# A change to a kernel

A Trainium2 kernel in raw Bass. Each change is traced through the code before it is run; then its result is given, and at the end why.

## The inputs

From the reference program:

~~~python
kernel_name = 'mk_conv_attn_hybrid_d4_conv_nchw512_r4_ca5826'
~~~

The reference program's inputs, by name, type and shape:

~~~text
x: float32 [4, 128, 16, 32]
L0_conv_w_qkv: float32 [128, 384]
L0_conv_b_qkv: float32 [384]
L0_conv_w_out: float32 [128, 128]
L0_conv_b_out: float32 [128]
L0_conv_gamma1: float32 [128]
L0_conv_beta1: float32 [128]
L0_conv_gamma2: float32 [128]
L0_conv_beta2: float32 [128]
L1_conv_Wq: float32 [192, 128]
L1_conv_Wk: float32 [192, 128]
L1_conv_Wv: float32 [128, 128]
L1_conv_Wout: float32 [128, 128]
L1_conv_bout: float32 [128]
L2_attn_in_proj_weight: float32 [384, 128]
L2_attn_in_proj_bias: float32 [384]
L2_attn_out_weight: float32 [128, 128]
L2_attn_out_bias: float32 [128]
L2_ffn_W1: float32 [512, 128]
L2_ffn_b1: float32 [512]
L2_ffn_W2: float32 [512, 512]
L2_ffn_b2: float32 [512]
L2_ffn_W3: float32 [128, 512]
L2_ffn_b3: float32 [128]
L3_attn_Wq: float32 [128, 128]
L3_attn_Wk: float32 [128, 128]
L3_attn_Wv: float32 [128, 128]
L3_attn_Wff1: float32 [128, 128]
L3_attn_bff1: float32 [128]
L3_attn_Wff2: float32 [128, 128]
L3_attn_bff2: float32 [128]
L3_ffn_gate_w: float32 [8, 128]
L3_ffn_base_w1: float32 [8, 256, 128]
L3_ffn_spline_w1: float32 [8, 256, 128, 8]
L3_ffn_scaler_w1: float32 [8, 256, 128]
L3_ffn_base_w2: float32 [8, 256, 128]
L3_ffn_spline_w2: float32 [8, 256, 128, 8]
L3_ffn_scaler_w2: float32 [8, 256, 128]
L3_ffn_base_w3: float32 [8, 128, 256]
L3_ffn_spline_w3: float32 [8, 128, 256, 8]
L3_ffn_scaler_w3: float32 [8, 128, 256]
~~~

## The kernel

This version passes the check below. Parts that the changes do not touch are left out, as marked.

~~~python
from contextlib import ExitStack
import numpy as np
import concourse.bass as bass
from concourse import mybir
F32 = mybir.dt.float32
BF16 = mybir.dt.bfloat16
F16 = mybir.dt.float16
ALU = mybir.AluOpType
ACT = mybir.ActivationFunctionType
AX = mybir.AxisListType
B = 4
C = 128
# ... lines 13 to 20 left out
NE = 8
FF = 256
NB = 8
NF = NB + 1
# ... lines 25 to 37 left out
class Signals:
    def __init__(self, nc, stage):
        self.nc, self.stage, self.sem, self.per, self.n = nc, stage, {}, {}, {}
# ... lines 41 to 44 left out
    def up(self, ins, name, by=1):
        ins.then_inc(self.sem[name], by)
        self.n[name] += by
    def seq(self, eng, ins, name, i=None):
        self.up(ins, name)
        self.wait(eng, name, self.n[name], i)
    def wait(self, eng, name, n, i=None):
        if i is None:
            if n > 0:
                eng.wait_ge(self.sem[name], n)
        elif self.per[name]:
            eng.wait_ge(self.sem[name], i * self.per[name] + n)
# ... lines 57 to 59 left out
def layer_norm_pe(pe, sg, ones, src, sq, mean_ps, var_ps, k, i, src_sig, src_n):
    sg.wait(pe, src_sig, src_n, i)
    sg.up(pe.matmul(mean_ps, ones, src, start=True, stop=True), "ln_mean")
    sg.wait(pe, "ln_sq", k, i)
    sg.up(pe.matmul(var_ps, ones, sq, start=True, stop=True), "ln_var")
# ... lines 65 to 68 left out
    sg.up(act.activation(sd, var_ps, ACT.Sqrt, bias=eps), "ln_sd")
def layer_norm_dve(dve, sg, src, xc, sd, mean_ps, dst, k, i, gamma=None, beta=None):
    sg.wait(dve, "ln_mean", k, i)
    sg.seq(dve, dve.tensor_tensor(xc, src, mean_ps, ALU.subtract), "ln_cent", i)
    sg.wait(dve, "ln_sd", k, i)
    sg.seq(dve, dve.reciprocal(sd, sd), "dve_step", i)
    if gamma is None:
        sg.seq(dve, dve.tensor_tensor(dst, xc, sd, ALU.mult), "ln_out", i)
    else:
        sg.seq(dve, dve.tensor_tensor(xc, xc, sd, ALU.mult), "dve_step", i)
        sg.seq(dve, dve.tensor_scalar(dst, xc, gamma, beta, ALU.mult, ALU.add), "ln_out", i)
def inverse_root_act(act, sg, sd, var_ps, eps, var_sig, n, done):
    sg.wait(act, var_sig, n)
    sg.up(act.activation(sd, var_ps, ACT.Sqrt, bias=eps), done)
def global_attention(nc, t):
    UNITS, TASKS = HEADS * QT, 2 * B
    GROUPS = 4
    with ExitStack() as ctx:
# ... lines 87 to 90 left out
        sg = Signals(nc, "global")
        sg.add(ga_loads=0, ga_loads_sp=0, x_load=0, preset=0, zeros=0, zero_rows=0, ew_load=0, ew_scaled=0, ew_store=0,
# ... lines 93 to 104 left out
        rr, oT, on = sb("rr", [P, S]), sb("oT", [P, S]), sb("on", [P, S])
# ... lines 106 to 113 left out
        raw = ExpertWeights(sb, 0)
# ... lines 115 to 118 left out
        a = t.dram
# ... lines 120 to 139 left out
        def _(sp):
            for b in range(B):
                sg.up(sp.dma_start(xb[b][:], x_dram[b]), "x_load", 16)
            for dst, src in loads[0::2]:
                sg.up(sp.dma_start(dst, src), "ga_loads_sp", 16)
        @block.gpsimd
        def _(pool):
            for dst, src in loads[1::2]:
                sg.up(pool.dma_start(dst, src), "ga_loads", 16)
# ... lines 149 to 155 left out
            raw.load(pool, a, NE - 1, sg, "ew_load")
# ... lines 157 to 161 left out
            raw.store(pool, t, NE - 1, sg, "ew_store")
            sg.wait(pool, "ew_store", 16 * ExpertWeights.STORES)
# ... lines 164 to 319 left out
        def _(act):
# ... lines 321 to 330 left out
            def projected(n, name, dst, p):
                l, k = layer(n), 0 if name == "qm" else 2
                if name == "qm":
# ... lines 334 to 337 left out
                    sg.up(act.activation(dst[n % 2][p][:], pM[:], ACT.Identity, scale=scaled(p), **more), "qm")
                else:
# ... lines 340 to 342 left out
                    sg.up(act.activation(dst[n % 3][p][:], pM[:], ACT.Identity, scale=mask(p), bias=bias0[:, 2 + p:3 + p] if l == 0 else mark(p)), "khat")
# ... lines 344 to 388 left out
        def _(dve):
# ... lines 390 to 468 left out
                    sg.up(dve.tensor_scalar(on[:], xc[0][:], cols[:, 5:6], cols[:, 6:7], ALU.mult, ALU.add), "on")
# ... lines 470 to 488 left out
            for n in range(TASKS + 2):
                for u in range(UNITS):
# ... lines 491 to 500 left out
                    if n == TASKS and u >= 22:
                        if u == 22:
                            sg.wait(dve, "ew_load", 16 * ExpertWeights.LOADS)
                        for k in range(3 * (u - 22), min(3 * (u - 22) + 3, ExpertWeights.PARTS)):
                            ins = raw.scale(dve, k)
# ... lines 506 to 514 left out
def batch_attention(nc, t):
    with ExitStack() as ctx:
# ... lines 517 to 520 left out
        sg = Signals(nc, "batch")
        sg.add(ba_loads=0, zs_done=1, qkv_ps=B, qkv_done=B, ba_step=4 * B + 6, ba_shift=1, ba_exp=1, attn_done=B, ot_ps=1,
               ot_done=1, proj_ps=1, x3_done=1)
# ... lines 524 to 533 left out
        a = t.dram
# ... lines 535 to 538 left out
        def _(sp):
            for dst, src in loads:
                sg.up(sp.dma_start(dst, src), "ba_loads", 16)
# ... lines 542 to 583 left out
                    ins = dve.tensor_tensor(sc[:, b], sc[:, b], mx[:, b:b + 1, :].to_broadcast([P, B, HEADS]), ALU.subtract)
                    if b < B - 1:
                        sg.seq(dve, ins, "ba_step", i)
                sg.seq(dve, ins, "ba_shift", i)
                sg.wait(dve, "ba_exp", 1, i)
                sg.seq(dve, dve.tensor_reduce(rs[:], bykey, AX.X, ALU.add), "ba_step", i)
                sg.seq(dve, dve.reciprocal(rs[:], rs[:]), "ba_step", i)
                for b in range(B):
                    sg.seq(dve, dve.tensor_tensor(prod[:].rearrange("p (k h d) -> p k h d", k=B, h=HEADS),
                                                  values.rearrange("p k (h d) -> p k h d", d=DH),
                                                  sc[:, b].rearrange("p k (h o) -> p k h o", o=1).to_broadcast([P, B, HEADS, DH]),
                                                  ALU.mult), "ba_step", i)
                    sg.seq(dve, dve.tensor_reduce(o[:, b, :], prod[:].rearrange("p (k c) -> p c k", k=B), AX.X, ALU.add), "ba_step", i)
                    ob = o[:, b, :].rearrange("p (h d) -> p h d", d=DH)
                    sg.seq(dve, dve.tensor_tensor(ob, ob, rs[:, b, :].rearrange("p (h o) -> p h o", o=1).to_broadcast([P, HEADS, DH]),
                                                  ALU.mult), "attn_done", i)
                sg.wait(dve, "proj_ps", 1, i)
                sg.seq(dve, dve.scalar_tensor_tensor(out=tile(t.x3), in0=pp[:].rearrange("p (b n) -> p b n", b=B), scalar=bo[:, 0:1],
                                                     in1=tile(t.x2), op0=ALU.add, op1=ALU.add), "x3_done", i)
        for name in sg.per:
            if sg.per[name]:
                sg.check(name)
def flow(nc, t):
    NV = KH * B
    GROUPS = [(0, 1), (2, 3)]
    G = len(GROUPS)
    LIFT = 4096.0
    BLOCKS = [("h", 1, 1), ("h", 1, 2), ("h", 0, 2), ("h", 0, 1), ("h", 1, 0), ("l", 0, 3), ("h", 0, 0), ("l", 1, 0), ("l", 1, 1),
              ("l", 1, 2), ("l", 0, 0), ("h", 2, 0), ("h", 3, 1), ("l", 0, 1), ("h", 3, 0), ("h", 2, 1), ("l", 2, 0), ("l", 2, 1),
              ("l", 3, 0), ("l", 3, 1), ("l", 1, 3), ("l", 0, 2), ("l", 3, 2), ("h", 3, 2), ("h", 3, 3), ("l", 2, 3), ("l", 2, 2),
              ("h", 2, 2), ("l", 3, 3), ("h", 0, 3), ("h", 2, 3), ("h", 1, 3)]
    with ExitStack() as ctx:
        def sb(name, shape, dt=F32):
            return ctx.enter_context(nc.sbuf_tensor(name, shape, dt))
        sg = Signals(nc, "flow")
        sg.add(fl_loads=0, y_mm=0, y_step=0, y_act=0, w13_ps=0, w13_done=0, v_ps=0, prep=0, part=0, rest=0,
               ones_set=0, wm_ps=0, zeros=0, cleared=0, scales=0, large_set=0, k_ps=0, slope=0, states=0)
        sg.add(ew_load=0, ew_scaled=1, ew_store=0)
        step = dict(u1=4 * G, h1=8 * G, lo1=4 * G, u2=4 * G, h2=8 * G, lo2=4 * G, copied=4, seed1=4, seed2=4, base=6, hsum=3, hist=1)
        sg.add(**{name: UN * k for name, k in step.items()})
        sg.add(ready=0, turned=0)
        def wait(eng, name, n, w):
            sg.wait(eng, name, w * step[name] + n)
        def turn(eng):
            eng.wait_ge(sg.sem["ready"], 2)
            eng.drain()
        w1, w3n, w2f, w13f, w3 = sb("w1", [P, HID]), sb("w3n", [P, HID]), sb("w2f", [P, KH, HID]), sb("w13f", [P, KH, HID]), sb("w3", [P, KH, C])
        W2, W13 = sb("W2", [P, NP, KH, HID], F16), sb("W13", [P, NP, KH, HID], F16)
        W2D, W13D = sb("W2D", [P, KH, HID], F16), sb("W13D", [P, KH, HID], F16)
        b1, b2, b3 = sb("b1", [P, KH]), sb("b2", [P, KH]), sb("b3", [P, 1])
        yc, ysq, ysd, y0, b3dt = sb("yc", [P, B]), sb("ysq", [P, B]), sb("ysd", [P, B]), sb("y0", [P, B]), sb("b3dt", [P, 1])
        wb3, hb = sb("wb3", [P, KH]), sb("hb", [P, NV])
        r, y1, b2s, zero = sb("r", [P, 4, NV]), sb("y1", [P, NV]), sb("b2s", [P, NV]), sb("zero", [P, B], F16)
        third, minus, twice, base = sb("third", [P, NV]), sb("minus", [P, NV]), sb("twice", [P, NV]), sb("base", [P, NV])
        wmax, wpow, winv, wdiag = sb("wmax", [P, 2]), sb("wpow", [2, 1]), sb("winv", [2, 1]), sb("wdiag", [2, 4])
        wscale, wup, unscale2, coefs = sb("wscale", [P, 2]), sb("wup", [P, 2]), sb("unscale2", [P, 1]), sb("coefs", [P, 3])
        wtop, large = sb("wtop", [P, 1]), sb("large", [P, 1], mybir.dt.int32)
        COEFS = [c * WLOW / WMAX for c in (DT / 2, DT, DT / 6)]
        H1, H2 = sb("H1", [P, NV, 3], F16), sb("H2", [P, NV, 3], F16)
        h1, h2 = sb("h1", [P, NV, 3]), sb("h2", [P, 4, NV, 3])
        L1, L2 = sb("L1", [P, NV, 3], F16), sb("L2", [P, NV, 3], F16)
        inner, outer, both = sb("inner", [P, NV]), sb("outer", [P, NV]), sb("both", [P, NV])
        hist = sb("hist_h", [P, KH, S, B])
        slope, Y, ones1 = sb("slope_d", [P, S, B]), sb("Y", [P, B, S]), sb("ones1", [P, S])
        raw = ExpertWeights(sb, "f")
        p1, p2 = (ctx.enter_context(nc.psum_tensor(n, [P, KH, S], F32)) for n in ("p1", "p2"))
        pw = [p1[:, n, :] for n in range(2)]
        py, pv = p2[:, 0, :], p2[:, 1, :]
        cols = lambda x, q: x[:, B * q[0]:B * q[-1] + B]
        mb = lambda x: x.rearrange("p (m b) -> p m b", b=B)
        flat = lambda x: x.rearrange("p n s -> p (n s)")
        sums = lambda x: x[:, :, 0:B]
        splits = [(w2f[:], lambda q: W2[:, q]), (w13f[:], lambda q: W13[:, q])]
        a = t.dram
        col = lambda ap: ap.rearrange("(p o) -> p o", o=1)
        loads = [(w1[:], a["ff_w1"]), (w3n[:], a["L2_ffn_W3"]), (w2f[:], a["ff_w2"]), (w3[:], a["ff_w3"]), (b1[:], a["ff_b1"]),
                 (b3[:], col(a["L2_ffn_b3"]))] + [(b2[:, m:m + 1], col(a["L2_ffn_b2"][P * m:P * m + P])) for m in range(KH)]
        block = ctx.enter_context(nc.Block())
        @block.sync
        def _(sp):
# ... lines 664 to 673 stand in the diff
            sg.up(pool.memset(minus[:], -4.0 / 3.0), "ones_set")
            sg.up(pool.memset(hist[:, :, STEPS:S, :], 0.0), "ones_set")
            sg.up(pool.memset(zero[:], 0.0), "zeros")
            for x in (H1, H2):
                sg.up(pool.memset(x[:, :, 1], LIFT), "zeros")
                sg.up(pool.memset(x[:, :, 2], 0.0), "zeros")
            sg.up(pool.memset(h1[:, :, 1], 0.0), "zeros")
            sg.up(pool.memset(h1[:, :, 2], -1.0), "zeros")
            for e in range(4):
                sg.up(pool.memset(h2[:, e, :, 1], 0.0), "zeros")
                sg.up(pool.memset(h2[:, e, :, 2], -1.0), "zeros")
            sg.wait(pool, "ones_set", 3)
            with pool.Fori(0, STEPS // UN) as i:
                turn(pool)
                for w in range(UN):
                    wait(pool, "copied", 1, w)
                    sg.seq(pool, pool.tensor_tensor(third[:], r[:, 3, :], minus[:], ALU.mult), "base")
                    sg.seq(pool, pool.tensor_tensor(third[:], third[:], r[:, 3, :], ALU.add), "base")
                    sg.seq(pool, pool.tensor_tensor(third[:], third[:], hb[:], ALU.add), "base")
                    wait(pool, "copied", 3, w)
                    sg.seq(pool, pool.tensor_tensor(twice[:], r[:, 1, :], r[:, 1, :], ALU.add), "base")
                    sg.seq(pool, pool.tensor_tensor(twice[:], twice[:], r[:, 0, :], ALU.add), "base")
                    sg.up(pool.tensor_tensor(base[:], twice[:], third[:], ALU.add), "base")
                    wait(pool, "h2", 6 * G, w)
                    sg.seq(pool, pool.tensor_tensor(inner[:], h2[:, 1, :, 0], h2[:, 2, :, 0], ALU.add), "hsum")
                    wait(pool, "h2", 8 * G, w)
                    sg.seq(pool, pool.tensor_tensor(outer[:], h2[:, 0, :, 0], h2[:, 3, :, 0], ALU.add), "hsum")
                    sg.seq(pool, pool.tensor_tensor(both[:], inner[:], outer[:], ALU.add), "hsum")
                    sg.up(pool.tensor_tensor(hist[:, :, bass.ds(UN * i + w, 1), :].rearrange("p m o b -> p m (o b)"), mb(both[:]),
                                             mb(inner[:]), ALU.add), "hist")
                    if w == 0:
                        pool.sem_clear(sg.sem["ready"])
                for name in step:
                    pool.wait_ge(sg.sem[name], UN * step[name])
                pool.drain()
                for name in step:
                    pool.sem_clear(sg.sem[name])
                pool.drain().then_inc(sg.sem["ready"], 2)
                pool.drain().then_inc(sg.sem["turned"], 1)
        def product(pe, w, e, out, W, WD, H, L, high, low, done):
            left, owed, high_in, low_in = [2 * KH] * KH, list(GROUPS), 0, 0
            for part, k, m in BLOCKS:
                group = next(n for n, q in enumerate(GROUPS) if k in q) + 1
                if part == "h" and group > high_in:
                    wait(pe, high, 2 * (G * e + group) - 1, w)
                    high_in = group
                if part == "l" and group > low_in:
                    wait(pe, low, G * e + group, w)
                    low_in = group
                left[m] -= 1
                columns = slice(B * k, B * k + B)
                terms = [(W[:, q, k, P * m:P * m + P], H[:, columns, 0]) for q in range(NP)] if part == "h" else [
                    (WD[:, k, P * m:P * m + P], L[:, columns, 1])]
                for n, (weights, x) in enumerate(terms):
                    ins = pe.matmul(out[:, m, 0:B], weights, x, start=False, stop=(left[m] == 0 and n == len(terms) - 1), skip_group_check=True)
                if owed and all(left[c] == 0 for c in owed[0]):
                    sg.up(ins, done)
                    owed.pop(0)
            assert not owed
        @block.tensor
        def _(pe):
            sg.wait(pe, "fl_loads", 16 * len(loads))
            sg.up(pe.matmul(py[:, 0:B], t.ones[:], t.x3[:, :, 0], start=True, stop=True), "y_mm")
            sg.wait(pe, "y_act", 1)
            sg.up(pe.matmul(py[:, 0:B], t.ones[:], ysq[:], start=True, stop=True), "y_mm")
            for k in range(KH):
                if k >= 2:
                    sg.wait(pe, "w13_done", k - 1)
                sg.up(pe.matmul(pw[k % 2], w3n[:, P * k:P * k + P], w1[:], start=True, stop=True), "w13_ps")
            sg.wait(pe, "y_step", 3)
            for m in range(KH):
                pe.matmul(pv[:, B * m:B * m + B], w1[:, P * m:P * m + P], y0[:], start=True, stop=True)
            for m in range(KH):
                ins = pe.matmul(pv[:, NV + m:NV + m + 1], w1[:, P * m:P * m + P], b3[:], start=True, stop=True)
            sg.up(ins, "v_ps")
            sg.wait(pe, "scales", 2)
            sg.up(pe.transpose(py[0:2, :P], wmax[:], t.ident[:]), "wm_ps")
            sg.wait(pe, "scales", 8)
            sg.up(pe.matmul(py[:, 0:4], t.ones[0:2, :], wdiag[:], start=True, stop=True), "wm_ps")
            sg.wait(pe, "rest", 2)
# ... lines 754 to 775 left out
        def _(act):
# ... lines 777 to 791 left out
            for n, (wd, whole) in enumerate(((W2D, W2), (W13D, W13))):
                sg.wait(act, "part", n + 1)
                sg.up(act.activation(wd[:], whole[:, 0], ACT.Copy, scale=1.0 / LIFT), "part")
# ... lines 795 to 801 left out
                            for n, q in enumerate(GROUPS):
                                wait(act, "u1", G * (e - 1) + n + 1, w)
                                for x in (H1, h1):
                                    sg.up(act.activation(mb(cols(x[:, :, 0], q)), sums(p1[:, q[0]:q[-1] + 1]), ACT.Tanh, scale=factor[c]), "h1")
                            if e == 0:
                                wait(act, "hsum", 0, w)
                            wait(act, "seed1", e + 1, w)
                            for n, q in enumerate(GROUPS):
                                wait(act, "u2", G * e + n + 1, w)
                                for x in (H2[:, :, 0], h2[:, e, :, 0]):
                                    sg.up(act.activation(mb(cols(x, q)), sums(p2[:, q[0]:q[-1] + 1]), ACT.Tanh, scale=scale), "h2")
            sg.wait(act, "large_set", 1)
            is_large = act.value_load(large[0:1, 0:1], min_val=0, max_val=1)
            counted = dict(sg.n)
            with act.If(is_large == 0):
                steps(WLOW / WMAX, COEFS)
            sg.n.update(counted)
            with act.Else():
                steps(unscale2[:, 0:1], [coefs[:, n:n + 1] for n in range(3)])
        @block.vector
        def _(dve):
            sg.wait(dve, "y_mm", 1)
            sg.seq(dve, dve.tensor_tensor(yc[:], t.x3[:, :, 0], py[:, 0:B], ALU.subtract), "y_step")
            sg.wait(dve, "y_act", 2)
            sg.seq(dve, dve.reciprocal(ysd[:], ysd[:]), "y_step")
            sg.seq(dve, dve.tensor_tensor(y0[:], yc[:], ysd[:], ALU.mult), "y_step")
            sg.wait(dve, "v_ps", 1)
            wide = lambda x: x.rearrange("p (m o) -> p m o", o=1).to_broadcast([P, KH, B])
            sg.seq(dve, dve.tensor_copy(wb3[:], pv[:, NV:NV + KH]), "prep")
            sg.seq(dve, dve.tensor_scalar(b3dt[:], b3[:], DT, None, ALU.mult), "prep")
            sg.seq(dve, dve.tensor_tensor(mb(y1[:]), mb(pv[:, 0:NV]), wide(b1[:]), ALU.add), "prep")
            sg.seq(dve, dve.tensor_reduce(wmax[:, 0:1], w2f[:].rearrange("p k n -> p (k n)"), AX.X, ALU.max, apply_absolute_value=True), "scales")
            sg.wait(dve, "w13_done", KH)
            sg.seq(dve, dve.tensor_reduce(wmax[:, 1:2], w13f[:].rearrange("p k n -> p (k n)"), AX.X, ALU.max, apply_absolute_value=True), "scales")
            sg.wait(dve, "wm_ps", 1)
            sg.seq(dve, dve.tensor_reduce(wpow[:], py[0:2, 0:P], AX.X, ALU.max), "scales")
            sg.seq(dve, dve.tensor_scalar(wpow[:], wpow[:], WLOW, None, ALU.max), "scales")
            bits = lambda x: x.bitcast(mybir.dt.int32)
            sg.seq(dve, dve.tensor_scalar(bits(wpow[:]), bits(wpow[:]), 255 << 23, None, ALU.bitwise_and), "scales")
            sg.seq(dve, dve.tensor_scalar(bits(winv[:]), bits(wpow[:]), -1, 254 << 23, ALU.mult, ALU.add), "scales")
            for n, x in enumerate((wpow, winv)):
                sg.seq(dve, dve.tensor_scalar(wdiag[:, 2 * n:2 * n + 2], t.ident[0:2, 0:2], x[:, 0:1], None, ALU.mult), "scales")
            sg.wait(dve, "wm_ps", 2)
            sg.seq(dve, dve.tensor_reduce(wtop[:], py[:, 0:2], AX.X, ALU.max), "prep")
            sg.seq(dve, dve.tensor_scalar(large[:], wtop[:], WLOW / C, None, ALU.is_gt), "large_set")
            sg.seq(dve, dve.tensor_scalar(wscale[:], py[:, 2:4], C * WMAX, None, ALU.mult), "scales")
            sg.seq(dve, dve.tensor_scalar(wup[:], py[:, 2:4], C * WMAX, None, ALU.mult), "scales")
            sg.seq(dve, dve.tensor_scalar(unscale2[:], py[:, 0:1], C / WMAX, None, ALU.mult), "scales")
            for n, c in enumerate((DT / 2, DT, DT / 6)):
                sg.seq(dve, dve.tensor_scalar(coefs[:, n:n + 1], py[:, 1:2], C / WMAX * c, None, ALU.mult), "scales")
            sg.seq(dve, dve.tensor_scalar(mb(hb[:]), wide(wb3[:]), wup[:, 1:2], None, ALU.mult), "prep")
            sg.seq(dve, dve.tensor_scalar(mb(b2s[:]), wide(b2[:]), wup[:, 0:1], None, ALU.mult), "prep")
            for x, n in ((w2f[:], 0), (w13f[:], 1)):
                sg.seq(dve, dve.tensor_scalar(x, x, wscale[:, n:n + 1], None, ALU.mult), "scales")
            for q in range(NP - 1):
                for n, (full, split) in enumerate(splits):
                    sg.wait(dve, "part", 2 * q + n + 1)
                    sg.seq(dve, dve.tensor_tensor(full, full, split(q), ALU.subtract), "rest")
            sg.wait(dve, "part", 2 * NP)
            sg.wait(dve, "cleared", 2)
            dve.tensor_scalar(sums(p1), mb(y1[:]), wup[:, 1:2], 6.0 / DT, ALU.mult, ALU.mult).then_inc(sg.sem["ready"], 1)
            dve.tensor_copy(sums(p2), mb(b2s[:])).then_inc(sg.sem["ready"], 1)
            sg.wait(dve, "zeros", 5 + 2 + 8)
            def low(H, h, L, layer, e, n, w):
                wait(dve, f"h{layer}", 2 * (G * e + n + 1), w)
                sg.up(dve.tensor_tensor_scan(flat(cols(L, GROUPS[n])), flat(cols(H, GROUPS[n])), flat(cols(h, GROUPS[n])), -1.0, ALU.mult, ALU.add), f"lo{layer}")
            with dve.Fori(0, STEPS // UN) as i:
                turn(dve)
                for w in range(UN):
                    for e in range(4):
                        for n in range(G):
                            low(H1, h1, L1, 1, e, n, w)
                        before = r[:, (e + 3) % 4, :]
                        sg.up(dve.tensor_copy(mb(before), sums(p1)), "copied")
                        wait(dve, "copied", e + 1, w)
                        if e < 3:
                            seed = dve.scalar_tensor_tensor(out=sums(p1), in0=mb(r[:, 3, :]), scalar=(1.0 / 3.0, 1.0 / 3.0, 1.0 / 6.0)[e], in1=mb(hb[:]), op0=ALU.mult, op1=ALU.add)
                        else:
                            wait(dve, "base", 6, w)
                            seed = dve.scalar_tensor_tensor(out=sums(p1), in0=mb(r[:, 2, :]), scalar=2.0, in1=mb(base[:]), op0=ALU.mult, op1=ALU.add)
# ... lines 882 to 888 stand in the diff
                        for n in range(G):
                            low(H2, h2[:, e], L2, 2, e, n, w)
                        sg.up(dve.tensor_copy(sums(p2), mb(b2s[:])), "seed2")
            BLK = S // 4
            for j in range(4):
                sg.wait(dve, "k_ps", j + 1)
                sg.seq(dve, dve.tensor_scalar(slope[:, BLK * j:BLK * j + BLK, :].rearrange("p s b -> p (s b)"), pw[j % 2],
                                              DT / 6, b3dt[:, 0:1], ALU.mult, ALU.add), "slope")
            sg.seq(dve, dve.tensor_copy(Y[:, :, 0], y0[:]), "states")
            for b in range(B):
                sg.seq(dve, dve.tensor_tensor_scan(Y[:, b, 1:S], ones1[:, 0:STEPS], slope[:, 0:STEPS, b], y0[:, b:b + 1],
                                                   ALU.mult, ALU.add), "states")
            sg.seq(dve, dve.tensor_tensor(t.x4[:], t.x3[:], Y[:], ALU.add), "states")
        for name in sg.per:
            if sg.per[name]:
# ... lines 904 to 909 stand in the diff
    def load(self, eng, dram, e, sg, loaded):
        first, second = self.first, self.second
        whole = lambda n: dram[n][e]
        halves = lambda n: whole(n).rearrange("p (k x) -> p k x", k=2)
        for w in range(2):
            sg.up(eng.dma_start(first[:, w, 0:NB, :].rearrange("p c o -> p (c o)"), whole(f"spline{w + 1}")), loaded, 16)
            sg.up(eng.dma_start(first[:, w, NB, :], whole(f"base{w + 1}")), loaded, 16)
            sg.up(eng.dma_start(self.s12[:, w, :], whole(f"scaler{w + 1}")), loaded, 16)
# ... lines 918 to 923 stand in the diff
            x = first[:, n % 2, n // 2, :]
            return dve.tensor_tensor(x, x, self.s12[:, n % 2, :], ALU.mult)
        if n < 3 * NB:
            x = second[:, :, n - 2 * NB, :]
            return dve.tensor_tensor(x, x, self.s3[:], ALU.mult)
        x = (first if n == 3 * NB else second)[:, :, NB, :]
        return dve.tensor_scalar(x, x, 0.5, None, ALU.mult)
    def scale_half(self, dve, n, k):
        first, second = self.first, self.second
        if n < 2 * NB:
            x = first[:, n % 2, n // 2, C * k:C * k + C]
            return dve.tensor_tensor(x, x, self.s12[:, n % 2, C * k:C * k + C], ALU.mult)
        if n < 3 * NB:
            x = second[:, k, n - 2 * NB, :]
            return dve.tensor_tensor(x, x, self.s3[:, k, :], ALU.mult)
        x = (first if n == 3 * NB else second)[:, k, NB, :]
        return dve.tensor_scalar(x, x, 0.5, None, ALU.mult)
    def store(self, eng, t, e, sg, stored):
        whole = lambda x: x[e]
        sg.up(eng.dma_start(whole(t.w12_scaled), self.first[:].rearrange("p w c o -> p (w c o)")), stored, 16)
        sg.up(eng.dma_start(whole(t.w3_scaled), self.second[:].rearrange("p k c o -> p (k c o)")), stored, 16)
def window_attention(nc, t):
    with ExitStack() as ctx:
        def sb(name, shape, dt=F32):
            return ctx.enter_context(nc.sbuf_tensor(name, shape, dt))
        def ps(name):
            return ctx.enter_context(nc.psum_tensor(name, [P, S], F32))
        R = DIL
        sg = Signals(nc, "window")
        sg.add(wa_loads=0, vzero=0, xb_done=1, dve_step=3, ln_mean=2, ln_var=2, ln_sq=2, ln_sd=2, ln_cent=2, ln_out=2,
               wq_ps=1, wk_ps=1, wv_ps=1, wq_done=1, wk_done=1, wv_done=1, wqm=HEADS, wscore=HEADS, wmask=HEADS, wmax=2 * HEADS,
               wprob=HEADS, wpadw=HEADS, wsum=3 * HEADS, wnorm=HEADS, wtrans=HEADS, wcopy=HEADS, wpv=HEADS, wo_done=1,
               f_ps=1, f_done=1, g_ps=1, g_done=1, x5_done=1, logit_ps=1, wa_end=3)
        xb, z, xc, sq, sd = (sb("w" + n, [P, S]) for n in ("xb", "z", "xc", "sq", "sd"))
        qT, kT, xa, f, g, x5, z5 = (sb("w" + n, [P, S]) for n in ("qT", "kT", "xa", "f", "g", "x5", "z5"))
        qm = [sb(f"wqm{n}", [P, S]) for n in range(2)]
        V = sb("wV", [P, R, HEADS * VW])
        sc = [sb(f"wsc{n}", [P, R, P]) for n in range(2)]
        PT = [sb(f"wPT{n}", [P, R, P]) for n in range(2)]
        m, padw, rs = ([sb(f"w{name}{n}", [P, R]) for n in range(2)] for name in ("m", "padw", "rs"))
        w = {n: sb("wa_" + n, [P, C]) for n in ("q", "k", "v", "f1", "f2")}
        bias, gate, band, pads = sb("wa_bias", [P, 2]), sb("wa_gate", [P, NE]), sb("wa_band", [P, P]), sb("wa_pads", [P, 2])
        pS, pT, pM = [ps("wpS0"), ps("wpS1")], [ps("wpT0"), ps("wpT1")], [ps(f"wpM{n}") for n in range(3)]
        pO = ps("wpO")
        a = t.dram
        col = lambda ap: ap.rearrange("(p o) -> p o", o=1)
        loads = [(w["q"][:], a["L3_attn_Wq"]), (w["k"][:], a["L3_attn_Wk"]), (w["v"][:], a["L3_attn_Wv"]), (w["f1"][:], a["L3_attn_Wff1"]),
                 (w["f2"][:], a["L3_attn_Wff2"]), (bias[:, 0:1], col(a["L3_attn_bff1"])), (bias[:, 1:2], col(a["L3_attn_bff2"])),
                 (gate[:], a["gate_t"]), (band[:], a["c_band"]), (pads[:], a["c_pads"])]
        res = lambda x, r: x[:, r:S:R]
        one = lambda ap: ap.rearrange("p (o s) -> p o s", o=1)
        block = ctx.enter_context(nc.Block())
        @block.sync
        def _(sp):
            for dst, src in loads:
                sg.up(sp.dma_start(dst, src), "wa_loads", 16)
        @block.gpsimd
        def _(pool):
            sg.up(pool.memset(V[:], 0.0), "vzero")
        @block.tensor
        def _(pe):
            sg.wait(pe, "wa_loads", 16 * len(loads))
            with pe.Fori(0, B) as i:
                layer_norm_pe(pe, sg, t.ones[:], xb[:], sq[:], pM[0][:], pM[1][:], 1, i, "xb_done", 1)
                sg.wait(pe, "ln_out", 1, i)
                sg.up(pe.matmul(pM[0][:], w["q"][:], z[:], start=True, stop=True), "wq_ps")
                sg.up(pe.matmul(pM[1][:], w["k"][:], z[:], start=True, stop=True), "wk_ps")
                for r in range(R):
                    ins = pe.matmul(pM[2][:, r * P:(r + 1) * P], res(z, r), w["v"][:], start=True, stop=True)
                sg.up(ins, "wv_ps")
                def score(h):
                    sg.wait(pe, "wqm", h + 1, i)
                    if h == 0:
                        sg.wait(pe, "wk_done", 1, i)
                    if h >= 2:
                        sg.wait(pe, "wmask", h - 1, i)
                    for r in range(R):
                        ins = pe.matmul(pS[h % 2][:, r * P:(r + 1) * P], res(qm[h % 2], r), res(kT, r), start=True, stop=True)
                    sg.up(ins, "wscore")
                def weigh(h):
# ... lines 1004 to 1116 left out
def experts(nc, t, out_dram):
# ... lines 1118 to 1122 left out
    with ExitStack() as ctx:
# ... lines 1124 to 1127 left out
        sg = Signals(nc, "experts")
# ... lines 1129 to 1132 left out
        sem = sg.sem
        I32 = mybir.dt.int32
        W12, W3 = [sb(f"W12_{n}", [P, 2, NF, FF]) for n in range(2)], [sb(f"W3_{n}", [P, 2, NF, C]) for n in range(2)]
        FX, F2 = [sb(f"FX{n}", [P, NF, TWO]) for n in range(2)], sb("F2", [P, NF, 2, TILE])
# ... lines 1137 to 1152 left out
        a = t.dram
# ... lines 1154 to 1171 left out
        def _(sp):
            for dst, src in ((cen[:], a["c_centres"]), (tri[:], a["c_tri"]), (steps[:], a["c_steps"])):
                sp.dma_start(dst, src).then_inc(sem["ex_const"], 16)
            sp.wait_ge(sem["idx_done"], 1)
            which = {}
            def load_first(n):
                which[n] = sp.value_load(expert[0:1, n:n + 1], min_val=0, max_val=NE - 1)
                sp.dma_start(W12[n % 2][:].rearrange("p w c o -> p (w c o)"),
                             t.w12_scaled[bass.ds(which[n], 1)].rearrange("o p x -> (o p) x")).then_inc(sem[f"w12_load{n % 2}"], 16)
            def load_second(n):
                sp.dma_start(W3[n % 2][:].rearrange("p w c o -> p (w c o)"),
                             t.w3_scaled[bass.ds(which[n], 1)].rearrange("o p x -> (o p) x")).then_inc(sem[f"w3_load{n % 2}"], 16)
            def load_rows(m):
                sp.dma_start(xs[m % 2][:], t.rows_in[TWO * m:TWO * m + TWO].rearrange("(q p) c -> p q c", p=P)).then_inc(sem[f"xs_load{m % 2}"], 16)
            def store(n):
                sp.wait_ge(sem["ys_done"], n + 1)
                sp.dma_start(t.rows_out[TILE * n:TILE * n + TILE].rearrange("(q p) c -> p q c", p=P), ys[:]).then_inc(sem["ys_stored"], 16)
# ... lines 1189 to 1191 left out
            sp.wait_ge(sem["scattered"], 16 * 2 * NT)
            load_rows(0)
            load_rows(1)
            for n in range(NT_E):
                if n + 1 < NT_E:
                    if n:
                        sp.wait_ge(sem["l2_ps"], n)
                    load_second(n + 1)
                if n % 2 == 0 and n // 2 + 2 < MACROS:
                    sp.wait_ge(sem["xz_ps"], n // 2 + 1)
                    load_rows(n // 2 + 2)
                if n + 2 < NT_E:
                    sp.wait_ge(sem["l1_ps"], 2 * n + 2)
                    load_first(n + 2)
                if n:
                    store(n - 1)
            store(NT_E - 1)
            for b in range(B):
                sp.wait_ge(sem["x6_done"], b + 1)
                sp.dma_start(out_dram[:, b, :], t.x5[:, b, :]).then_inc(sem["final"], 16)
            sp.wait_ge(sem["final"], 16 * B)
# ... lines 1213 to 1228 left out
        def _(pe):
# ... lines 1230 to 1246 left out
            def first(n):
# ... lines 1248 to 1255 left out
                for w in range(2):
                    for o in range(2):
                        for f in range(NF):
                            ins = pe.matmul(ph[w][n % 2][:, TILE * o:TILE * o + TILE], W12[n % 2][:, w, f, P * o:P * o + P],
                                            FX[m % 2][:, f, TILE * (n % 2):TILE * (n % 2) + TILE], start=(f == 0), stop=(f == NF - 1),
                                            skip_group_check=True)
                    ins.then_inc(sem["l1_ps"], 1)
            def second(n):
# ... lines 1264 to 1266 left out
                for at, f in enumerate([NB] + list(range(NB))):
# ... lines 1268 to 1274 left out
                    ins.then_inc(sem["l2_used" if at < NF - 1 else "l2_ps"], 1)
# ... lines 1276 to 1284 left out
            first(0)
            for n in range(NT_E):
                if n + 1 < NT_E:
                    first(n + 1)
                if n:
                    result(n - 1)
                second(n)
# ... lines 1292 to 1301 left out
        def _(act):
# ... lines 1303 to 1322 left out
            def item(k, src, f):
                if k >= D:
                    act.wait_ge(sem["feat"], k + 1 - D)
                act.activation(dist[k % D][:], src, ACT.Abs, scale=2.5, bias=cen[:, f:f + 1]).then_inc(sem["abs_done"], 1)
# ... lines 1327 to 1372 left out
        def _(dve):
# ... lines 1374 to 1403 left out
            src = 0
            for by in (1, 2, 4, 8):
                dve.tensor_copy(run[1 - src][:, 0:by], run[src][:, 0:by])
                step(dve.tensor_tensor(run[1 - src][:, by:NT], run[src][:, by:NT], run[src][:, 0:NT - by], ALU.add))
                src = 1 - src
            total = run[src][:, NT - 1, :]
# ... lines 1410 to 1424 left out
            step(dve.tensor_tensor(run[src][:], run[src][:], cnt[:], ALU.subtract))
            step(dve.scalar_tensor_tensor(out=run[src][:], in0=begins[:].rearrange("p (o e) -> p o e", o=1).to_broadcast([P, NT, NE]),
                                          scalar=float(TILE), in1=run[src][:], op0=ALU.mult, op1=ALU.add))
            step(dve.tensor_tensor(run[src][:], run[src][:], pt[:, 0:NT * NE].rearrange("p (n e) -> p n e", e=NE), ALU.add))
            for j in range(2):
                step(dve.tensor_tensor(run[1 - src][:], run[src][:], pick[:, j], ALU.mult))
                step(dve.tensor_reduce(slot_f[:, j], run[1 - src][:], AX.X, ALU.add))
            step(dve.tensor_copy(slots[:], slot_f[:].rearrange("p j n -> p (j n)")))
            dve.sem_inc(sem["idx_done"], 1)
            def finish(k, dst, used, n):
# ... lines 1435 to 1437 left out
                dve.tensor_tensor(dst, sq[k % D][:], dist[k % D][:], ALU.add if on_act(k) else ALU.subtract).then_inc(sem["feat"], 1)
# ... lines 1439 to 1447 left out
            for n in range(NT_E):
                for f in range(NB):
                    target[start_of[n] + f] = (f2(f), "l2_used" if f < NB - 1 else "l2_ps", (NF - 1) * (n - 1) + f + 2 if f < NB - 1 else n)
# ... lines 1451 to 1481 left out
            for n in range(NT_E):
                dve.wait_ge(sem["g_tanh"], n + 1)
                dve.wait_ge(sem["g_done"], n + 1)
                if n:
                    dve.wait_ge(sem["l2_used"], (NF - 1) * (n - 1) + 1)
# ... lines 1487 to 1547 left out
def conv_attn_hybrid(nc, dram, out_dram):
    t = Stage()
    t.dram = dram
    with ExitStack() as ctx:
# ... lines 1552 to 1557 left out
        t.w12_scaled = nc.dram_tensor("w12_scaled", (NE, P, 2 * NF * FF), F32).ap()
        t.w3_scaled = nc.dram_tensor("w3_scaled", (NE, P, 2 * NF * C), F32).ap()
# ... lines 1560 to 1565 left out
def laid_out(x):
# ... lines 1567 to 1576 left out
    for n in (1, 2):
        a[f"spline{n}"] = x[f"L3_ffn_spline_w{n}"].transpose(0, 2, 3, 1).reshape(NE, P, -1)
        a[f"base{n}"] = x[f"L3_ffn_base_w{n}"].transpose(0, 2, 1)
        a[f"scaler{n}"] = x[f"L3_ffn_scaler_w{n}"].transpose(0, 2, 1)
    for n in ("spline", "base", "scaler"):
# ... lines 1582 to 1584 left out
def kernel(**inputs):
# ... lines 1586 to 1588 left out
    arrays, dram = {}, {}
    for name, v in {**laid_out({n: np.asarray(v) for n, v in inputs.items()}), **shape_constants()}.items():
        v = np.ascontiguousarray(v)
        arrays["in_" + name] = v
        dram[name] = nc.dram_tensor("in_" + name, v.shape, mybir.dt.from_np(v.dtype), kind="ExternalInput").ap()
    out = nc.dram_tensor("out_x", (B, C, S), F32, kind="ExternalOutput").ap()
    conv_attn_hybrid(nc, dram, out.rearrange("b c s -> c b s"))
    r = _run(nc, [arrays], core_ids=[0])
    return r.results[0]["out_x"].reshape(B, C, 16, 32)
~~~

## The check

Each version is built for the chip and then run in the instruction-level simulator with its race detector on. The run must end, and the outputs must be finite and agree with the reference within bounds. A version can fail by a data race, a semaphore race, a deadlock, NaN or inf, wrong values, a read of memory that it has not written, or a refusal by the build. The simulator fills memory that was never written with NaN and refuses most reads of bytes that still belong to an earlier tile.

## Change 1, to the kernel above

~~~diff
--- before.py
+++ after.py
@@ -664,10 +664,9 @@
             for dst, src in loads:
                 sg.up(sp.dma_start(dst, src), "fl_loads", 16)
             for e in range(STEPS // UN):
-                raw.load(sp, t.dram, e, sg, "ew_load")
+                raw.load_slowly(sp, t.dram, e, sg, "ew_load")
                 sg.wait(sp, "ew_scaled", e + 1)
-                raw.store(sp, t, e, sg, "ew_store")
-                sg.wait(sp, "ew_store", 16 * ExpertWeights.STORES * (e + 1))
+                raw.store_slowly(sp, t, e, sg, "ew_store")
         @block.gpsimd
         def _(pool):
             sg.up(pool.memset(ones1[:], 1.0), "ones_set")
@@ -882,7 +881,7 @@
                         sg.up(seed, "seed1")
                         if e == 1 and 4 <= w < 4 + 2 * ExpertWeights.PARTS:
                             if w == 4:
-                                dve.wait_ge(sg.sem["ew_load"], i * (16 * ExpertWeights.LOADS) + 16 * ExpertWeights.LOADS)
+                                dve.wait_ge(sg.sem["ew_load"], i * (16 * ExpertWeights.SLOW_LOADS) + 16 * ExpertWeights.SLOW_LOADS)
                             ins = raw.scale_half(dve, (w - 4) // 2, w % 2)
                             if w == 3 + 2 * ExpertWeights.PARTS:
                                 sg.up(ins, "ew_scaled")
@@ -904,6 +903,7 @@
                 sg.check(name)
 class ExpertWeights:
     LOADS, STORES, PARTS = 9, 2, 3 * NB + 2
+    SLOW_LOADS = 3 * (NB + 2)
     def __init__(self, sb, n):
         self.first, self.second = sb(f"raw12_{n}", [P, 2, NF, FF]), sb(f"raw3_{n}", [P, 2, NF, C])
         self.s12, self.s3 = sb(f"raw_s12_{n}", [P, 2, FF]), sb(f"raw_s3_{n}", [P, 2, C])
@@ -918,6 +918,31 @@
         sg.up(eng.dma_start(second[:, :, 0:NB, :].rearrange("p k c o -> p k (c o)"), halves("spline3")), loaded, 16)
         sg.up(eng.dma_start(second[:, :, NB, :], halves("base3")), loaded, 16)
         sg.up(eng.dma_start(self.s3[:], halves("scaler3")), loaded, 16)
+    def load_slowly(self, eng, dram, e, sg, loaded):
+        def piece(dst, src):
+            sg.wait(eng, loaded, max(0, sg.n[loaded] - 16))
+            sg.up(eng.dma_start(dst, src), loaded, 16)
+        whole = lambda n: dram[n][e]
+        halves = lambda n: whole(n).rearrange("p (k x) -> p k x", k=2)
+        for w in range(2):
+            for c in range(NB):
+                piece(self.first[:, w, c, :], whole(f"spline{w + 1}")[:, FF * c:FF * c + FF])
+            piece(self.first[:, w, NB, :], whole(f"base{w + 1}"))
+            piece(self.s12[:, w, :], whole(f"scaler{w + 1}"))
+        for c in range(NB):
+            piece(self.second[:, :, c, :], halves("spline3")[:, :, C * c:C * c + C])
+        piece(self.second[:, :, NB, :], halves("base3"))
+        piece(self.s3[:], halves("scaler3"))
+    def store_slowly(self, eng, t, e, sg, stored):
+        def piece(dst, src):
+            sg.wait(eng, stored, max(0, sg.n[stored] - 16))
+            sg.up(eng.dma_start(dst, src), stored, 16)
+        first, second = self.first[:].rearrange("p w c o -> p (w c o)"), self.second[:].rearrange("p k c o -> p (k c o)")
+        for n in range(2 * NF):
+            piece(t.w12_scaled[e][:, FF * n:FF * n + FF], first[:, FF * n:FF * n + FF])
+        for n in range(NF):
+            piece(t.w3_scaled[e][:, FF * n:FF * n + FF], second[:, FF * n:FF * n + FF])
+        sg.wait(eng, stored, sg.n[stored])
     def scale(self, dve, n):
         first, second = self.first, self.second
         if n < 2 * NB:
~~~

### Trace

1. The hunks in order.
   - Hunk 1, SP in `flow`: `load` and `store` become `load_slowly` and `store_slowly`. The outer `ew_store` wait goes. Buffers are `raw.first`, `raw.second`, `raw.s12`, `raw.s3` and DRAM `w12_scaled`, `w3_scaled`.
   - Hunk 2, DVE: the wait on `ew_load` scales with `SLOW_LOADS`.
   - Hunk 3: `SLOW_LOADS = 3 * (NB + 2)`.
   - Hunk 4: two methods, each with a `piece` that waits on its own semaphore at the current count minus 16, then issues a DMA worth 16.

2. Does the constant match the pieces? NB = 8, so SLOW_LOADS = 30. Each `w` gives 8 spline pieces, one base and one scaler, so two give 20. The second part gives 8 + 1 + 1 = 10. The total is 30, or 480 per expert. DVE waits for `i * 480 + 480`: 480 in trip 0, 960 in trip 1 and 1920 in trip 3. SP puts exactly those totals on `ew_load`. The counts agree.

3. Do the load pieces cover the tensors?
   - `self.first[:, w, c, :]` is [128, 256] and takes source columns 256c to 256c+255. With c = 0, 3, 7 that is 0, 768 and 1792, ending at 2048 = NB*FF.
   - `halves("spline3")` has x = 8*128 = 1024, and its slice 128c to 128c+127 for both k gives [128, 2, 128], which is the shape of `second[:, :, c, :]`.
   - Base goes to row NB and scalers go to `s12` and `s3`, as in `load`. Every byte that `scale_half` reads is written.

4. Do the store pieces cover the tensors? `first` flattened is 2*9*256 = 4608 columns, and 18 pieces of 256 end at 4608. `second` flattened is 2*9*128 = 2304, and 9 pieces of 256 end at 2304. Both sides use the same flat slice, so the layout in DRAM is unchanged. There are 27 pieces, or 432 per expert.

5. Are buffers reused safely between experts? The removed line waited for all stores before the next load. `store_slowly` ends with `sg.wait(eng, stored, sg.n[stored])`, which is 432 after e = 0 and 864 after e = 1. All stores have then read `raw`, so the next load cannot overwrite unread bytes. That closes the removed wait.

6. Can stores start before scaling ends? `sg.wait(sp, "ew_scaled", e + 1)` still stands before them. The increment is attached to the last `scale_half`, at w = 3 + 52 = 55. DVE operations before it on the same queue are interleaved with later operations and waits, as before. Nothing here changes.

7. Is there a cycle? SP in load e needs only its own DMA completions. DVE in trip i needs load i, which needs stores i-1, which need scaling i-1, and that was done in the previous trip. The waits of `piece` always ask for less than has been issued. No instruction waits on a later one.

8. What does each `piece` wait establish? Its lines are
   `sg.wait(eng, loaded, max(0, sg.n[loaded] - 16))` and
   `sg.up(eng.dma_start(dst, src), loaded, 16)`.
   First trips of e = 0:
   - piece 0: n = 0, no wait, issued, n = 16.
   - piece 1: n - 16 = 0, `Signals.wait` skips n = 0, issued, n = 32. Pieces 0 and 1 are both in flight.
   - piece 2: waits for 16, while pieces 0 and 1 can together deliver up to 32.
   
   Which DMA supplies the 16? The Trainium skill's page on DMA says that completion is not FIFO per issuing engine, and that when two DMAs in flight share one semaphore, a wait can be filled by the later one's early engine completions. Here 16 can be 16 from piece 0, 16 from piece 1, or a mixture.

9. Does the ambiguity persist? A middle trip, piece 15: n = 240, the wait is for 224. The previous wait, 208 before piece 14, did not guarantee piece 13, and even piece 12 may be partly owed. So several pieces may be outstanding and any of them can bring the count to 224. Last trip, piece 29: n = 464, the wait is for 448, with 464 possible. At e = 1, piece 0 waits for 464 of 480; all 480 have landed by then, since DVE waited for them before scaling. From piece 2 of e = 1, waiting for 496 of a possible 512, it is open again.

10. The same in the stores: piece 2 waits for `ew_store` 16 with 32 issued, and the last piece, 26, waits for 400 with 416 issued. Only the closing wait for 432 is a full total that one set of increments can meet.

11. Does the ambiguity harm data? The pieces write disjoint slices, and the consumers are gated by full totals: 480 for DVE and 432 for the next load. No SBUF or DRAM bytes depend on the partial waits, so neither a data race nor wrong values follows. The check, however, also names a wait that different increments can meet as a fault, whether or not data rests on it.

12. Is this pattern new among the printed lines? The `fl_loads`, `ba_loads` and `wa_loads` groups are issued together and those of their waits that are printed ask for the full total. Streams in `experts` with two slots use `w12_load{n % 2}`, `w3_load{n % 2}` and `xs_load{m % 2}`, one semaphore per slot. The old `ew_load` was waited on only at 144 per expert. A partial threshold with two DMAs in flight on one semaphore appears only in `piece`. Lines that wait on `x_load` are left out and settle nothing.

13. Weighing. Counts, slices, reuse and liveness all close. The remaining fault is the partial wait in `piece`, present from the third load of the first expert on every schedule, on a queue without completion order. A semaphore race is the expected first failure. The doubt is whether the detector objects to a pacing wait that guards no data; if it does not, the version should pass.

Verdict before the run: it fails with a semaphore race (chance of passing: 27 in 100).

### Result

The version failed with a semaphore race.

~~~text
SemaphoreRace: SP (I-3907) waits for semaphore $119 flow_ew_load >= 16, which can be met by SP (I-3904) (incremented it to 16) and also by SP (I-3905) (incremented it to 32): on hardware the wait may pass after either.
~~~

## Trying a fix

Step 8 found it: SP's I-3907 is piece 2's wait for `flow_ew_load` 16, with I-3904 and I-3905 both in flight and able to meet it. Each piece must ask for everything issued, so no other increment can stand in. Step 10's stores need the same cure.

~~~diff
--- before.py
+++ after.py
@@ -921,5 +921,5 @@
     def load_slowly(self, eng, dram, e, sg, loaded):
         def piece(dst, src):
-            sg.wait(eng, loaded, max(0, sg.n[loaded] - 16))
+            sg.wait(eng, loaded, sg.n[loaded])
             sg.up(eng.dma_start(dst, src), loaded, 16)
         whole = lambda n: dram[n][e]
@@ -936,5 +936,5 @@
     def store_slowly(self, eng, t, e, sg, stored):
         def piece(dst, src):
-            sg.wait(eng, stored, max(0, sg.n[stored] - 16))
+            sg.wait(eng, stored, sg.n[stored])
             sg.up(eng.dma_start(dst, src), stored, 16)
         first, second = self.first[:].rearrange("p w c o -> p (w c o)"), self.second[:].rearrange("p k c o -> p (k c o)")
~~~

Piece 1 now waits for 16 with only piece 0 issued, and piece 2 for 32 with exactly 32 issued. Every later increment is issued after the wait, so it cannot meet it. The totals stay 480 and 432 per expert, and no semaphore is added. One piece at a time is in flight, and nothing SP waits for lies ahead of it, so no cycle arises. What remains is a fault in the pieces that the first message hid. Chance of passing: 93 in 100.

The patched version passed the check.

The run confirms that full-total waits pass; the patched version was not run on a chip. The patch cures the fault and gives up the overlap of two pieces. No run tested the store line alone. In the text of the try, "Each piece must ask for everything issued" is too strong: two alternating semaphores, as in `w12_load{n % 2}`, could also pace. No further printed place needs mending.

## Why change 1 failed

For DMA increments of 16, as here, a wait for at least a count is sound against an increment that it did not count only if that increment is ordered after the wait or after the increments counted. The increment of piece 1 is ordered after neither. The Trainium skill's DMA page supports this: completion is not FIFO per issuing engine. Before the change, SP issued a whole expert's loads or stores and the printed waits asked for their full total.

On a chip the early wait would only loosen the pacing. The pieces are disjoint, DVE waits for 480 per expert, and `sg.wait(eng, stored, sg.n[stored])` closes each store, so the code shows no harm to data (not run).

The trace in hindsight. The verdict before the run was right, and step 8 decided it.

Step 11 overstates one thing: the check lists a semaphore race as a failure but does not say that a wait which different increments can meet is one; the message says so. Steps 2, 9 and 10 hold when recounted, with thresholds of 224 and 448 in the loads and 400 in the stores.

The result settles the doubt in step 13: the checker objects to a pacing wait although no data rests on it. The pattern of step 10, in the stores, is absent from the patched version, but no run reported it by itself. Step 12 set aside the left-out waits on `x_load` and did not rest on them.

To carry over. When a change paces DMAs on one shared semaphore, compare each threshold with the total issued before it: a threshold one DMA short of that total, with two in flight, can be met by either, even if all data consumers wait for the full count.
